# A change to a kernel

A Trainium2 kernel in raw Bass. Each change is traced through the code before it is run; then its result is given, and at the end why.

## The inputs

From the reference program:

~~~python
kernel_name = 'mk_lm_tower_d1_tok_ids512_r4_189e75'
~~~

The reference program's inputs, by name, type and shape:

~~~text
x: int32 [128, 128]
L0_tok_weight: float32 [12500, 128]
L0_tok_num_value: int32 [12500]
L0_tok_is_num: bool [12500]
L0_attn_Wq: float32 [128, 512]
L0_attn_Wkv: float32 [128, 1024]
L0_attn_scale: float32 [8]
L0_attn_mix_pre: float32 [8, 8]
L0_attn_mix_post: float32 [8, 8]
L0_attn_Wout: float32 [512, 128]
L0_attn_bout: float32 [128]
L0_ffn_Wr_sp: float32 [128, 8]
L0_ffn_br_sp: float32 [8]
L0_ffn_Wr_fq: float32 [128, 8]
L0_ffn_br_fq: float32 [8]
L0_ffn_Ws1: float32 [128, 512]
L0_ffn_bs1: float32 [512]
L0_ffn_Ws2: float32 [512, 128]
L0_ffn_bs2: float32 [128]
L0_ffn_W1_sp: float32 [8, 128, 512]
L0_ffn_b1_sp: float32 [8, 512]
L0_ffn_W2_sp: float32 [8, 512, 128]
L0_ffn_b2_sp: float32 [8, 128]
L0_ffn_W1_fq: float32 [8, 128, 512]
L0_ffn_b1_fq: float32 [8, 512]
L0_ffn_W2_fq: float32 [8, 512, 128]
L0_ffn_b2_fq: float32 [8, 128]
~~~

## The kernel

This version passes the check below. Parts that the changes do not touch are left out, as marked.

~~~python
from contextlib import ExitStack
import concourse.bass as bass
from concourse import mybir
F32 = mybir.dt.float32
F32R = mybir.dt.float32r
BF16 = mybir.dt.bfloat16
I32 = mybir.dt.int32
U8 = mybir.dt.uint8
ALU = mybir.AluOpType
ACT = mybir.ActivationFunctionType
X_AXIS = mybir.AxisListType.X
P = 128
VOCAB, D = 12500, 128
B, N = 128, 128
TILES = B * N // P
H, DH = 8, 64
HD = H * DH
HC = HD // P
# ... lines 19 to 37 left out
RING = EACH
BATCH = 8
LATE = TILES - 2 * BATCH
VR = VOCAB // P
REST = VOCAB - VR * P
VS = VR + 1
VC = 8
CHUNKS = -(-VS // VC)
# ... lines 46 to 56 left out
class Chain:
    def __init__(self, eng, sem):
        self.eng, self.sem, self.n, self.at = eng, sem, 0, None
    def inc(self, ins):
        self.n += 1
        ins.then_inc(self.sem, 1)
    def wait(self, apart=False):
        if self.at is None:
            self.eng.wait_ge(self.sem, self.n)
        else:
            i, first, per, before = self.at
            self.eng.wait_ge(self.sem, i * per + (self.n - first * per))
            if apart:
                self.eng.nop(nofuse=True)
    def __call__(self, ins):
        self.inc(ins)
        self.wait()
    def enter(self, i, first, per):
        self.at = (i, first, per, self.n)
    def leave(self, rounds):
        _, _, per, before = self.at
        assert self.n - before == per, (self.n - before, per)
        self.n = before + per * rounds
        self.at = None
def pipelined(eng, step, body, first, last, lead, end, chain=None, per=0):
    for t in range(-lead, first * body):
        step(0, t)
    with eng.Fori(first, last) as i:
# ... lines 85 to 88 left out
        if chain:
            chain.leave(last - first)
    for t in range(last * body, end):
        step(0, t)
def build(nc, x, weight, num_value, is_num, Wq, Wkv, scale, mix_pre, mix_post, Wout, bout,
# ... lines 94 to 97 left out
    answered = [nc.dram_tensor(f"answered_{b}", (ROWS, D), F32).ap() for b in ("sp", "fq")]
    with ExitStack() as whole:
        def keep(name, shape, dt=F32):
            return whole.enter_context(nc.sbuf_tensor(name, shape, dt))
        ident = keep("ident", [P, P])
        h_sb = keep("h_sb", [P, TILES * D])
        ids = keep("ids", [P, B], I32)
        slots = keep("slots", [P, TILES * BANKS], I32)
        gates = keep("gates", [P, TILES * BANKS])
        x2 = [keep(f"x2_{k}", [P, D]) for k in range(16)]
        to_row = [keep(f"to_row{k}", [P, BATCH * BANKS], I32) for k in range(2)]
# ... lines 109 to 111 left out
        first.loaded, first.s_hi, first.s_lo = (whole.enter_context(nc.semaphore(n)) for n in ("w_loaded", "w_hi", "w_lo"))
        with ExitStack() as s:
# ... lines 114 to 119 left out
            off_diag = s.enter_context(nc.sbuf_tensor("off_diag", [P, N], I32))
            setup(nc, x, weight, num_value, is_num, Wq, Wkv, scale, mix_pre, mix_post, Wout,
                  bout, Wr_sp, br_sp, Wr_fq, br_fq, table, sent, ident, ids, mats, masked, off_diag, h_sb, zeros, C)
            attention(nc, banks[0], banks[2], first, C, table, sent, ident, h_sb, ids, slots,
                      gates, norm2, x2, to_row, mats, masked, off_diag, zeros, s_zeroed)
        acc = keep("acc", [P, TILES * D])
        rows = [keep(f"rows{k}", [P, 2, D]) for k in range(RING)]
        s_in = [whole.enter_context(nc.semaphore(f"in{k}")) for k in range(RING)]
        for which in range(3):
            feed_forward(nc, which, banks, first, bs2, sent, x2, to_row, answered, ident, h_sb, slots, gates, norm2, acc,
                         rows, s_in, out.rearrange("b n d -> (b n) d"))
class RouterConstants:
    def __init__(self, sb):
# ... lines 133 to 136 left out
        self.rank, self.rank_i = sb("rank", [P, E]), sb("rank_i", [P, E], I32)
# ... lines 138 to 143 left out
        self.w1, self.w2 = sb(f"w1_{k}", [P, FF]), sb(f"w2_{k}", [P, FC, D])
        self.w1_hi, self.w1_lo = sb(f"w1_hi{k}", [P, FF], F32R), sb(f"w1_lo{k}", [P, FF], F32R)
        self.b1_c, self.b2_b = sb(f"b1_{k}", [P, FC]), sb(f"b2_{k}", [P, D])
def load_expert(sp, weights, e, slot, sem):
    W1, b1, W2, b2 = weights
    if len(W1.shape) == 3:
        W1, b1, W2, b2 = (t[bass.ds(e, 1)] for t in weights)
        src = (W1.rearrange("o d f -> (o d) f"), b1.rearrange("o (c p) -> p (o c)", p=P),
               W2.rearrange("o (c p) d -> p (o c) d", p=P), b2.to_broadcast([P, D]))
    else:
        src = (W1, b1.rearrange("(c p) -> p c", p=P), W2.rearrange("(c p) d -> p c d", p=P),
               b2.rearrange("(o d) -> o d", o=1).to_broadcast([P, D]))
    for dst, one in zip((slot.w1[:, :], slot.b1_c[:, :], slot.w2[:, :, :], slot.b2_b[:, :]), src):
        sp.dma_start(dst, one, allow_slow_non_contiguous=True).then_inc(sem, 16)
def split_expert(nc, dve, slot, s_hi, s_lo, count):
    nc.vector.tensor_copy(slot.w1_hi[:, :], slot.w1[:, :]).then_inc(s_hi, 1)
    dve.wait_ge(s_hi, count)
    nc.vector.tensor_tensor(slot.w1_lo[:, :], slot.w1[:, :], slot.w1_hi[:, :].bitcast(F32), ALU.subtract).then_inc(s_lo, 1)
# ... lines 162 to 167 stand in the diff
        return slice(c * CH, c * CH + rows_of(c) * D)
    with ExitStack() as s:
        def sb(name, shape, dt=F32):
            return s.enter_context(nc.sbuf_tensor(name, shape, dt))
        def pb(name, width):
# ... lines 173 to 184 stand in the diff
        turns = [sb(f"turns{k}", [P, CH]) for k in range(2)]
        angle = [sb(f"angle{k}", [P, CH]) for k in range(3)]
        wq = sb("wq", [P, HD])
        wkv = sb("wkv", [P, 2 * HD])
# ... lines 189 to 200 stand in the diff
        idx_i = sb("idx_i", [P, N], I32)
        idx_f = sb("idx_f", [P, N])
        ps_a = [pb(f"ps_a{k}", CH) for k in range(2)]
        ps_m = pb("ps_m", H * D)
        ps_t = pb("ps_t", 512)
        ps_c = pb("ps_c", 512)
        names = ("made", "num", "num_f", "numT", "numT_out", "angle", "whole", "reduced", "clamped", "sine", "done", "put",
                 "weights", "wT", "wT_out", "coef", "coefd", "coef_out", "mixed", "M", "hi", "lo")
        S = {n: sem("s_" + n) for n in names}
        s_row = [sem(f"s_row{k}") for k in range(4)]
        w_main = weight[0:P * VR, :].rearrange("(p r) d -> p (r d)", p=P)
        t_main = table[0:P * VR, :].rearrange("(p r) d -> p (r d)", p=P)
        block = s.enter_context(nc.Block())
        LAST_COL = slice(VR * D, VS * D)
        made = {}
        @block.gpsimd
        def _(pool):
# ... lines 218 to 235 stand in the diff
            link(nc.gpsimd.memset(minus[:, :], MASK_VAL))
            link.inc(nc.gpsimd.affine_select(out=off_diag[:, :], in_=off_diag[:, :], compare_op=ALU.not_equal, fill=0,
                                             base=0, pattern=[[-1, P]], channel_multiplier=1))
            link(nc.gpsimd.affine_select(out=head_of[:, :], in_=head_of[:, :], compare_op=ALU.is_ge, fill=0.0,
                                         base=0, pattern=[[1, HD]], channel_multiplier=-DH))
            link.inc(nc.gpsimd.affine_select(out=head_of[:, :], in_=head_of[:, :], compare_op=ALU.is_ge, fill=0.0,
                                             base=DH - 1, pattern=[[-1, HD]], channel_multiplier=DH))
            made["head_of"] = link.n
            def clamp(c):
                a = angle[c % 3][:, 0:rows_of(c) * D]
                pool.wait_ge(S["reduced"], c + 1)
                nc.gpsimd.tensor_scalar(a, a, PI_BELOW, -PI_BELOW, ALU.min, ALU.max).then_inc(S["clamped"], 1)
# ... lines 248 to 267 stand in the diff
                    for m in (*C.mv1, *C.mv2):
                        link.inc(nc.gpsimd.memset(m[:, :, :], 1.0))
                    link.inc(nc.gpsimd.iota(C.rank_i[:, :], [[-1, E]], base=E, channel_multiplier=0))
                    made["rank_i"] = link.n
                if c == 1:
                    link.wait()
                    link.inc(nc.gpsimd.affine_select(out=C.tri[:, :], in_=C.tri[:, :], compare_op=ALU.is_ge, fill=0.0,
                                                     base=0, pattern=[[1, P]], channel_multiplier=-1))
            link(nc.gpsimd.memset(zeros[:, :], 0.0))
        @block.sync
        def _(sp):
            sp.dma_start(num_i[:, 0:VR], num_value[0:P * VR].rearrange("(p r) -> p r", p=P)).then_inc(S["num"], 16)
            sp.dma_start(isn[:, 0:VR], is_num[0:P * VR].rearrange("(p r) -> p r", p=P)).then_inc(S["num"], 16)
            sp.wait_ge(S["made"], made["pads"])
            sp.dma_start(num_i[0:REST, VR:VS], num_value[P * VR:VOCAB].rearrange("(p o) -> p o", o=1)).then_inc(S["num"], 16)
            sp.dma_start(rest_isn[0:REST, 0:1], is_num[P * VR:VOCAB].rearrange("(p o) -> p o", o=1)).then_inc(S["num"], 16)
# ... lines 284 to 290 stand in the diff
                need(sp, s_row[c % 4], 16 * (c // 4))
                sp.dma_start(h_sb[:, cols(c)], w_main[:, cols(c)]).then_inc(s_row[c % 4], 16)
            one = slice((CHUNKS - 1) * CH, VR * D)
            sp.wait_ge(s_row[(CHUNKS - 1) % 4], 16 * ((CHUNKS - 1) // 4))
            sp.dma_start(h_sb[:, one], w_main[:, one]).then_inc(s_row[(CHUNKS - 1) % 4], 16)
            sp.dma_start(h_sb[0:REST, LAST_COL], weight[P * VR:VOCAB, :]).then_inc(s_row[(CHUNKS - 1) % 4], 16)
            for dst, src in ((C.wr[:, 0:E], Wr_sp), (C.wr[:, E:RE], Wr_fq),
                             (C.br_b[:, 0:E], br_sp.rearrange("(o e) -> o e", o=1).to_broadcast([P, E])),
                             (C.br_b[:, E:RE], br_fq.rearrange("(o e) -> o e", o=1).to_broadcast([P, E])),
                             (C.bout_b[:, :], bout.rearrange("(o e) -> o e", o=1).to_broadcast([P, D]))):
                sp.dma_start(dst, src).then_inc(S["put"], 16)
            for c in range(CHUNKS - 1):
                sp.wait_ge(S["done"], c + 1)
                sp.dma_start(t_main[:, cols(c)], h_sb[:, cols(c)]).then_inc(S["put"], 16)
            sp.wait_ge(S["done"], CHUNKS)
            sp.dma_start(t_main[:, one], h_sb[:, one]).then_inc(S["put"], 16)
            sp.dma_start(table[P * VR:VOCAB, :], h_sb[0:REST, LAST_COL]).then_inc(S["put"], 16)
            sp.wait_ge(S["put"], 16 * (5 + CHUNKS + 1))
# ... lines 309 to 319 stand in the diff
                need(act, S["reduced"], c - 1)
                t = turns[c % 2][:, 0:w]
                nc.scalar.activation(t, ps_a[c % 2][:, 0:w], ACT.Copy, bias=ROUND, scale=INV_TWO_PI).then_inc(S["whole"], 1)
                act.wait_ge(S["whole"], 2 * c + 1)
                nc.scalar.activation(t, t, ACT.Copy, bias=-ROUND).then_inc(S["whole"], 1)
            def sines(c):
# ... lines 326 to 373 stand in the diff
                    src = wq[:, c * P:(c + 1) * P] if k == 0 else wkv[:, (k - 1) * HD + c * P:(k - 1) * HD + (c + 1) * P]
                    ins = nc.tensor.transpose(ps_t[:, c * P:(c + 1) * P], src, ident[:, :])
                ins.then_inc(S["wT"], 1)
            def coefficients():
# ... lines 378 to 388 stand in the diff
                w = c // HC
                if c == HC:
                    pe.wait_ge(S["lo"], 1)
                if c == 0:
                    pe.wait_ge(S["wT_out"], 2)
                if c == HC:
                    pe.wait_ge(S["wT_out"], 3)
                pe.wait_ge(S["mixed"], c + 1)
                for half in range(2):
                    at = slice(half * 512, (half + 1) * 512)
                    ins = nc.tensor.matmul(ps_m[:, at], (wkT, wvT)[w][:, c % HC, :], mixed[:, c, at],
# ... lines 400 to 420 stand in the diff
            link(nc.vector.tensor_scalar(hi, q, 4097.0, None, ALU.mult))
            link(nc.vector.tensor_tensor(lo, hi, q, ALU.subtract))
            link(nc.vector.tensor_tensor(hi, hi, lo, ALU.subtract))
# ... lines 424 to 436 stand in the diff
                dve.wait_ge(S["whole"], 2 * c + 2)
                link(nc.vector.scalar_tensor_tensor(a, t, -TWO_PI_HI, a, ALU.mult, ALU.add))
                nc.vector.scalar_tensor_tensor(out, t, -TWO_PI_LO, a, ALU.mult, ALU.add).then_inc(S["reduced"], 1)
            def put_sines(c):
                n = rows_of(c)
                dve.wait_ge(s_row[c % 4], 16 * (c // 4 + 1 + (c == CHUNKS - 1)))
                dve.wait_ge(S["sine"], c + 1)
                nc.vector.copy_predicated(h_sb[:, cols(c)].rearrange("p (r d) -> p r d", r=n),
                                          mask[:, c * VC:c * VC + n].unsqueeze(2).to_broadcast([P, n, D]),
                                          angle[c % 3][:, 0:n * D].rearrange("p (r d) -> p r d", r=n)).then_inc(S["done"], 1)
            def low(w):
                dve.wait_ge(S["hi"], w + 1)
                nc.vector.tensor_tensor(mats["MN"[w] + "_lo"][:, :], ps_m[:, :], mats["MN"[w] + "_hi"][:, :].bitcast(F32),
                                        ALU.subtract).then_inc(S["lo"], 1)
            for c in range(CHUNKS):
# ... lines 452 to 463 stand in the diff
            low(1)
            link.wait()
def send(nc, sent, x2, to_row, t, b, sem):
    c = (t % BATCH) * BANKS + b
    nc.gpsimd.indirect_dma_start(
        sent[b], bass.IndirectOffsetOnAxis(ap=to_row[(t // BATCH) % 2][:, c:c + 1], axis=0),
        x2[t % 16][:, :], None, bounds_check=ROWS - 1, oob_is_err=False).then_inc(sem, 16)
def attention(nc, bank, shared, first, C, table, sent, ident, h_sb, ids, slots, gates, norm2,
              x2, to_row, mats, masked, off_diag, zeros, s_zeroed):
    BODY, FIRST, LAST, LEAD, END = 16, 2, 7, 12, TILES + 20
    GROUPS, QUADS = TILES // 2, TILES // 4
    LOGIT_COL, CUM_COL = D, D + BATCH * RE
    with ExitStack() as s:
        def sb(name, shape, dt=F32):
            return s.enter_context(nc.sbuf_tensor(name, shape, dt))
        def pb(name, cols):
            return s.enter_context(nc.psum_tensor(name, [P, cols], F32))
        def sem(name):
            return s.enter_context(nc.semaphore(name))
        chosen, carry, rank, mv1, mv2, var = C.chosen, C.carry, C.rank, C.mv1, C.mv2, C.var
        got = [sb(f"got{k}", [P, D]) for k in range(8)]
        gi = [sb(f"gi{k}", [P, 4], I32) for k in range(2)]
# ... lines 486 to 524 left out
        S = {n: sem("a_" + n) for n in names}
# ... lines 526 to 545 left out
        def _(sp):
            load_expert(sp, bank, 0, first, first.loaded)
            W1, b1, W2, _ = shared
            for dst, src in ((ws1[:, :], W1), (ws2[:, :, :], W2.rearrange("(c p) d -> p c d", p=P)),
                             (bs1_c[:, :], b1.rearrange("(c p) -> p c", p=P))):
                sp.dma_start(dst, src, allow_slow_non_contiguous=True).then_inc(S["head_w"], 16)
# ... lines 552 to 557 left out
        def _(pool):
            link = Chain(pool, S["pchain"])
            def step(i, k):
                j = k % 4
                if live(i, k - 2):
                    need(pool, S["rtot"], tile(i, k - 1))
                    need(pool, S["turned"], tile(i, k - 3))
                    nc.gpsimd.tensor_tensor(prob[k % 2][:, :].rearrange("p (g j) -> p g j", g=H),
                                            expd[k % 2][:, :].rearrange("p (g j) -> p g j", g=H),
                                            rtotal[k % 2][:, :].unsqueeze(2).to_broadcast([P, H, N]),
                                            ALU.mult).then_inc(S["normed"], 1)
# ... lines 569 to 581 left out
                if live(i, k + 7):
                    pool.wait_ge(s_got[(k + 7) % 8], landed(i, k + 7))
                    nc.gpsimd.tensor_tensor(h_sb[:, bass.ds(tile(i, k + 7) * D, D)], got[(k + 7) % 8][:, :],
                                            C.bout_b[:, :], ALU.add).then_inc(S["resid"], 1)
                if j == 0 and (live(i, k + 4) or live(i, k - 8)):
# ... lines 587 to 595 left out
                    link.inc(nc.gpsimd.tensor_scalar(var[:, 0:4], m1[:, :, 1], 1.0, EPS, ALU.mult, ALU.add))
                    link(nc.gpsimd.tensor_scalar(var[:, 4:8], m2[:, :, 1], 1.0, EPS, ALU.mult, ALU.add))
# ... lines 598 to 610 left out
        def _(pe):
            def step(i, k):
# ... lines 613 to 629 left out
                if live(i, k):
# ... lines 631 to 633 left out
                    cols = slice(b * N, (b + 1) * N)
                    hi, lo = xT_hi[:, m % 4, cols], xT_lo[:, m % 4, cols]
                    for n, (lhs, rhs) in enumerate(((hi, w_hi), (hi, w_lo), (lo, w_hi))):
# ... lines 637 to 641 left out
                if live(i, k - 3):
                    need(pe, S["normed"], tile(i, k - 2))
                    need(pe, S["u_out"], tile(i, k - 3))
                    for g in range(H):
                        mm = nc.tensor.transpose(ps_ut[:, g * N:(g + 1) * N], prob[(k - 3) % 2][:, g * N:(g + 1) * N], ident[:, :])
                    mm.then_inc(S["turned"], 1)
                if k % 2 and live(i, k + 3):
# ... lines 649 to 652 left out
                    for b in range(2):
                        mm = nc.tensor.transpose(ps_x[:, b * N:(b + 1) * N], x1[((k + 3) // 2) % 2][:, b * D:(b + 1) * D], ident[:, :])
# ... lines 655 to 679 left out
                if live(i, k - 3):
                    m, b = (k - 3) // 2, (k - 3) % 2
                    need(pe, S["turn_out"], tile(i, k - 2))
                    cols = slice(b * N, (b + 1) * N)
                    hi, lo = xT_hi[:, m % 4, cols], xT_lo[:, m % 4, cols]
                    for n, (lhs, rhs) in enumerate(((hi, "N_hi"), (hi, "N_lo"), (lo, "N_hi"))):
# ... lines 686 to 689 left out
                if j == 2 and live(i, k - 10):
                    need(pe, S["x2"], group(i, k - 10) + 2)
                    need(pe, S["xlo"], group(i, k + 2) + 1, GROUPS)
                    for b in range(4):
                        mm = nc.tensor.transpose(ps_x[:, b * N:(b + 1) * N], x2[(k - 10 + b) % 16][:, :], ident[:, :])
                    mm.then_inc(S["x2_turned"], 1)
                for n in head_stages(i, k):
                    if n < HEAD:
# ... lines 698 to 700 left out
                        for b in range(2):
                            c = (n % 2) * 512 + b * P
                            mm = nc.tensor.transpose(ps_ut[:, c:c + P], x1[n % 2][:, b * D:(b + 1) * D], ident[:, :])
# ... lines 704 to 726 left out
        def _(act):
            def step(i, k):
                j = k % 4
                def exps(heads):
                    for g in heads:
                        ins = nc.scalar.activation(expd[(k - 1) % 2][:, g * N:(g + 1) * N],
# ... lines 733 to 735 left out
                    return ins
                if live(i, k - 4):
                    need(act, S["u_made"], tile(i, k - 3))
                    need(act, S["pv"], tile(i, k - 5))
                    nc.scalar.activation(u[k % 2][:, :], ps_ut[:, :], ACT.Copy).then_inc(S["u_out"], 1)
                if j == 3 and live(i, k - 11):
# ... lines 742 to 744 left out
                    nc.scalar.activation(x2T[:, :], ps_x[:, :], ACT.Copy).then_inc(S["x2T"], 1)
# ... lines 746 to 749 left out
                if live(i, k - 3):
                    need(act, S["turned"], tile(i, k - 2))
                    need(act, S["pv"], tile(i, k - 4))
                    nc.scalar.activation(probT[(k - 3) % 2][:, :], ps_ut[:, :], ACT.Copy).then_inc(S["turn_out"], 1)
                if live(i, 2 * (k // 2 + 1)):
                    m = k // 2 + 1
                    for q in (2 * (k % 2), 2 * (k % 2) + 1):
                        need(act, S["w_made"], group(i, 2 * m) * 4 + q + 1)
                        need(act, S["scored"], tile(i, 2 * m) - 2)
                        nc.scalar.activation(w_hi[m % 2][:, :, 2 * q:2 * q + 2, :].rearrange("p b g j -> p g b j"),
                                             ps_w[q % 2][:, :].rearrange("p (g b j) -> p g b j", g=2, b=2),
                                             ACT.Copy).then_inc(S["w_hi"], 1)
                if k % 2 and live(i, k + 3):
# ... lines 763 to 765 left out
                    nc.scalar.activation(xT_hi[:, ((k + 3) // 2) % 4, :], ps_x[:, 0:2 * N], ACT.Copy).then_inc(S["xhi"], 1)
# ... lines 767 to 771 left out
                for n in head_stages(i, k):
                    if n < HEAD:
                        act.wait_ge(S["head_turned"], n + 1)
                        need(act, S["head_up"], n - 3)
                        nc.scalar.activation(xT_hi[:, n % 4, :], ps_ut[:, (n % 2) * 512:(n % 2) * 512 + GROUP],
                                             ACT.Copy).then_inc(S["head_xhi"], 1)
                    if 0 <= n - 1 < HEAD:
# ... lines 779 to 782 left out
                        for f in range(FC):
                            ins = nc.scalar.activation(hidden(expd[m % 2], f), hidden(ps_s, f), ACT.Gelu, bias=bs1_c[:, f:f + 1])
                        ins.then_inc(S["head_gelu"], 1)
            pipelined(act, step, BODY, FIRST, LAST, LEAD, END)
        @block.vector
        def _(dve):
# ... lines 789 to 791 left out
            def over_experts(t):
                return t[:, :].unsqueeze(2).to_broadcast([P, BATCH * BANKS, E])
            def step(i, k):
# ... lines 795 to 799 left out
                if j == 0 and live(i, k - 12):
                    c = (k - 12) % BATCH * RE
                    need(dve, S["logit"], quad(i, k - 12) + 1)
                    nc.vector.tensor_tensor(logits[:, c:c + 4 * RE].rearrange("p (t e) -> p t e", t=4),
                                            ps_o[:, LOGIT_COL + c:LOGIT_COL + c + 4 * RE].rearrange("p (t e) -> p t e", t=4),
                                            C.br_b[:, :].unsqueeze(1).to_broadcast([P, 4, RE]), ALU.add).then_inc(S["logit_out"], 1)
                if k % BATCH == 2 and live(i, k - 18):
                    need(dve, S["cum"], batch(i, k - 18) + 1)
                    nc.vector.tensor_tensor(counts[:, :].rearrange("p (t e) -> p t e", e=RE),
                                            ps_o[:, CUM_COL:CUM_COL + (BATCH + 1) * RE].rearrange("p (t e) -> p t e", e=RE),
                                            carry[:, :].unsqueeze(1).to_broadcast([P, BATCH + 1, RE]), ALU.add).then_inc(S["cum_out"], 1)
                route = iter(router(i, k))
                if live(i, k):
                    need(dve, S["scored"], tile(i, k + 1))
                    need_apart(dve, S["expd"], tile(i, k - 1))
                    nc.vector.copy_predicated(masked[k % 2][:, :].rearrange("p (g j) -> p g j", g=H),
                                              off_diag[:, :].unsqueeze(1).to_broadcast([P, H, N]),
# ... lines 817 to 823 left out
                if live(i, 2 * (k // 2 + 1)):
                    m = k // 2 + 1
                    for q in (2 * (k % 2), 2 * (k % 2) + 1):
                        need(dve, S["w_hi"], group(i, 2 * m) * 4 + q + 1)
                        dst, hi = (w[m % 2][:, :, 2 * q:2 * q + 2, :].rearrange("p b g j -> p g b j") for w in (w_lo, w_hi))
                        nc.vector.tensor_tensor(dst, ps_w[q % 2][:, :].rearrange("p (g b j) -> p g b j", g=2, b=2),
                                                hi.bitcast(F32), ALU.subtract).then_inc(S["w_lo"], 1)
                next(route, None)
                if j in (1, 2) and live(i, k - 8 - (j == 1)):
# ... lines 833 to 836 left out
                    for b in range(2):
# ... lines 838 to 840 left out
                        ins = nc.vector.tensor_scalar(x2[t % 16][:, :], h_sb[:, bass.ds(tile(i, t) * D, D)], mean, rs,
                                                      ALU.subtract, ALU.mult)
                    ins.then_inc(S["x2"], 1)
# ... lines 844 to 848 left out
                if k % 2 == 0 and live(i, k + 4):
                    need(dve, S["rstd"], quad(i, k) + 2)
                    need(dve, S["x_turned"], group(i, k + 2))
                    for b in range(2):
# ... lines 853 to 855 left out
                        ins = nc.vector.tensor_scalar(x1[((k + 4) // 2) % 2][:, b * D:(b + 1) * D], got[t % 8][:, :], mean, rs,
                                                      ALU.subtract, ALU.mult)
                    ins.then_inc(S["x_made"], 1)
# ... lines 859 to 861 left out
                if live(i, k - 4):
# ... lines 863 to 865 left out
                    nc.vector.tensor_tensor(hk, ps_o[:, 0:D], hk, ALU.add).then_inc(S["h1"], 1)
                if live(i, k + 8):
                    link.wait(apart=True)
                    ins = nc.vector.bn_aggr(mv1[((k + 8) // 4) % 2][:, k % 4, :], stat[j][:, :])
                    if j == 3:
                        ins.then_inc(S["stat1"], 1)
                    else:
                        link.inc(ins)
# ... lines 874 to 876 left out
                if k % 2 and live(i, k + 3):
                    need(dve, S["xhi"], group(i, k + 3) + 1)
                    c = ((k + 3) // 2) % 4
                    nc.vector.tensor_tensor(xT_lo[:, c, :], ps_x[:, 0:2 * N], xT_hi[:, c, :].bitcast(F32), ALU.subtract).then_inc(S["xlo"], 1)
                if live(i, k - 4):
                    link.wait(apart=True)
                    ins = nc.vector.bn_aggr(mv2[((k - 4) // 4) % 2][:, k % 4, :], stat[4 + j][:, :])
                    if j == 3:
                        ins.then_inc(S["stat2"], 1)
                    else:
                        link.inc(ins)
                for _ in route:
                    pass
                def head_norm(n):
                    need(dve, S["head_turned"], n - 1)
                    for b in range(2):
                        t = 2 * n + b
                        ins = nc.vector.tensor_scalar(x1[n % 2][:, b * D:(b + 1) * D], h_sb[:, t * D:(t + 1) * D],
                                                      norm2[:, 2 * t:2 * t + 1], norm2[:, 2 * t + 1:2 * t + 2],
                                                      ALU.subtract, ALU.mult)
                    ins.then_inc(S["head_made"], 1)
# ... lines 898 to 900 left out
                for n in head_stages(i, k):
                    if n == 0:
# ... lines 903 to 908 left out
                        link.inc(nc.vector.tensor_tensor(ws1_lo, w, ws1_hi.bitcast(F32), ALU.subtract))
                    if n + 1 < HEAD:
                        head_norm(n + 1)
                    if n < HEAD:
                        dve.wait_ge(S["head_xhi"], n + 1)
                        nc.vector.tensor_tensor(xT_lo[:, n % 4, :], ps_ut[:, (n % 2) * 512:(n % 2) * 512 + GROUP],
                                                xT_hi[:, n % 4, :].bitcast(F32), ALU.subtract).then_inc(S["head_xlo"], 1)
                    if 0 <= n - 2 < HEAD:
# ... lines 917 to 919 left out
                        nc.vector.tensor_tensor(h, ps_w[m % 2][:, 0:GROUP], h, ALU.add).then_inc(S["head_out"], 1)
            def router(i, k):
                at = k % BATCH
                if not live(i, k - 16 - at):
                    return
                if at == 0:
# ... lines 926 to 928 left out
                    link.wait()
                    link.inc(nc.vector.tensor_tensor(by_expert(work2), by_expert(logits), over_experts(top), ALU.is_equal))
                    nc.vector.tensor_tensor(by_expert(work), by_expert(logits), over_experts(top), ALU.subtract).then_inc(S["gate_in"], 1)
                    yield
                    link.wait()
                    link.inc(nc.vector.tensor_tensor(by_expert(work2), by_expert(work2),
                                                     rank[:, :].unsqueeze(1).to_broadcast([P, BATCH * BANKS, E]), ALU.mult))
                if at == 1:
                    link.wait()
                    link.inc(nc.vector.tensor_reduce(key[:, :], by_expert(work2), X_AXIS, ALU.max))
                    yield
                    link.wait()
                    nc.vector.tensor_tensor(by_expert(chosen)[:, 0:BATCH * BANKS, :], rank[:, :].unsqueeze(1).to_broadcast([P, BATCH * BANKS, E]),
                                            over_experts(key), ALU.is_equal).then_inc(S["chosen"], 1)
                if at == 2:
# ... lines 944 to 947 left out
                    link.wait()
# ... lines 949 to 953 left out
                if at == 3:
                    link.wait()
# ... lines 956 to 958 left out
                    link.wait()
# ... lines 960 to 964 left out
                    link.wait()
                    link.inc(nc.vector.tensor_copy(slots[:, bass.ds(c, BATCH * BANKS)], slot[:, :]))
                    nc.vector.tensor_tensor(to_row[((k - 19) // BATCH) % 2][:, :], slot[:, :], over[:, :], ALU.add).then_inc(S["routed"], 1)
            pipelined(dve, step, BODY, FIRST, LAST, LEAD, END, link, VCHAIN)
            link.wait()
def feed_forward(nc, which, banks, first, bs2, sent, x2, to_row, answered, ident, h_sb, slots, gates, norm2, acc,
# ... lines 971 to 980 left out
    with ExitStack() as s:
        def sb(n, shape, dt=F32):
            return s.enter_context(nc.sbuf_tensor(f"{name}_{n}", shape, dt))
        def sem(n):
            return s.enter_context(nc.semaphore(f"{name}_{n}"))
# ... lines 986 to 994 left out
        ps_h = [s.enter_context(nc.psum_tensor(f"{name}_ps_h{k}", [P, FC, G], F32)) for k in range(2)]
        ps_o = [s.enter_context(nc.psum_tensor(f"{name}_ps_o{k}", [P, 512], F32)) for k in range(2)]
        S = {n: sem(n) for n in ("turned", "xhi", "xlo", "up", "gelu", "down", "out")}
        S.update({n: sem(n) for n in (("index", "added", "late"), ("index", "added"), ("index", "rows", "part"))[which]})
# ... lines 999 to 1038 left out
        def _(sp):
            if which == 0:
                sp.dma_start(part[0][:, 0, :], bs2.rearrange("(o d) -> o d", o=1).to_broadcast([P, D])).then_inc(S["index"], 16)
            def step(i, k):
# ... lines 1043 to 1051 left out
                if routed and live(i, a) and not (which == 1 and isinstance(i, int) and group(i, a) < 4):
                    need(sp, S["turned"], group(i, a) - RING + 1)
                    sp.dma_start(rows[a % RING][:, :, :], dram_rows(sent[which], i, a)).then_inc(s_in[a % RING], 16)
                if which == 0 and isinstance(i, int) and 0 <= group(i, a) - GROUPS < 4:
                    sp.wait_ge(S["turned"], group(i, a) - RING + 1)
                    sp.wait_ge(S["late"], 16 * (TILES - LATE))
                    sp.dma_start(rows[a % RING][:, :, :], dram_rows(sent[1], i, a - GROUPS)).then_inc(s_in[a % RING], 16)
                if live(i, k - 1):
                    need(sp, S["out"], group(i, k))
                    dst = dram_rows(answered[which], i, k - 1) if routed else dram_rows(out, i, k - 1)
                    sp.dma_start(dst, res[(k - 1) % 2][:, :, :]).then_inc(s_put[(k - 1) % 2], 16)
# ... lines 1063 to 1072 left out
        def _(pe):
            def step(i, k):
# ... lines 1075 to 1084 left out
                if live(i, k):
# ... lines 1086 to 1089 left out
                    for f in range(FC):
                        hi, lo = slot[w].w1_hi[:, f * P:(f + 1) * P], slot[w].w1_lo[:, f * P:(f + 1) * P]
# ... lines 1092 to 1106 left out
        def _(act):
            def step(i, k):
                if live(i, k + 1):
# ... lines 1110 to 1112 left out
                    nc.scalar.activation(xT_hi[c][:, :], ps_x[c][:, 0:G], ACT.Copy).then_inc(S["xhi"], 1)
                if live(i, k):
# ... lines 1115 to 1117 left out
                    for f in range(FC):
                        ins = nc.scalar.activation(hid[c][:, f, :], ps_h[c][:, f, :], ACT.Gelu, bias=slot[side(k)].b1_c[:, f:f + 1])
                    ins.then_inc(S["gelu"], 1)
            pipelined(act, step, BODY, FIRST, LAST, 4, GROUPS + 2)
        @block.vector
        def _(dve):
            def step(i, k):
# ... lines 1125 to 1129 left out
                if not routed and live(i, k + 2):
                    need(dve, S["turned"], group(i, k) + 1)
                    for b in range(2):
                        t = tile(i, 2 * (k + 2) + b)
                        ins = nc.vector.tensor_scalar(rows[k % 2][:, b, :], h_sb[:, bass.ds(t * D, D)],
                                                      norm2[:, bass.ds(t * 2, 1)], norm2[:, bass.ds(t * 2 + 1, 1)],
                                                      ALU.subtract, ALU.mult)
                    ins.then_inc(S["rows"], 1)
                if live(i, k + 1):
                    c = (k + 1) % 2
                    need(dve, S["xhi"], group(i, k) + 2)
                    nc.vector.tensor_tensor(xT_lo[c][:, :], ps_x[c][:, 0:G], xT_hi[c][:, :].bitcast(F32), ALU.subtract).then_inc(S["xlo"], 1)
                if which == 1 and live(i, k - 1):
                    for t in gathered(k - 1):
# ... lines 1144 to 1146 left out
                        nc.vector.scalar_tensor_tensor(a, back[t % 8][:, :], gates[:, bass.ds(n * 2, 1)], a,
                                                       ALU.mult, ALU.add).then_inc(S["added"], 1)
                if live(i, k - 1):
                    c = (k - 1) % 2
                    if which == 2:
                        need(dve, S["out"], group(i, k) - 2)
                        for b in range(2):
# ... lines 1154 to 1156 left out
                            ins = nc.vector.scalar_tensor_tensor(part[c][:, b, :], back[t % 8][:, :], gates[:, bass.ds(n * 2 + 1, 1)],
                                                                 acc[:, bass.ds(n * D, D)], ALU.mult, ALU.add)
                        ins.then_inc(S["part"], 1)
# ... lines 1160 to 1166 left out
                    nc.vector.tensor_tensor(res[c][:, :, :], ps_o[c][:, 0:G].rearrange("p (b d) -> p b d", b=2), plus,
                                            ALU.add).then_inc(S["out"], 1)
                if head_tile(i, k - 2):
# ... lines 1170 to 1172 left out
                    nc.vector.scalar_tensor_tensor(one_out[:, :], one_back[:, :], gates[:, bass.ds(t * 2 + 1, 1)],
                                                   acc[:, bass.ds(t * D, D)], ALU.mult, ALU.add).then_inc(S["one_out"], 1)
# ... lines 1175 to 1185 left out
        def _(pool):
            if which == 0:
                pool.wait_ge(S["index"], 16)
                per = TILES // 16
                with pool.Fori(0, 16) as i:
                    at = bass.ds(i * (per * D), per * D)
                    nc.gpsimd.tensor_tensor(acc[:, at].rearrange("p (t d) -> p t d", t=per),
                                            h_sb[:, at].rearrange("p (t d) -> p t d", t=per),
                                            part[0][:, 0, :].unsqueeze(1).to_broadcast([P, per, D]), ALU.add).then_inc(S["added"], 1)
# ... lines 1195 to 1237 left out
~~~

## The check

Each version is built for the chip and then run in the instruction-level simulator with its race detector on. The run must end, and the outputs must be finite and agree with the reference within bounds. A version can fail by a data race, a semaphore race, a deadlock, NaN or inf, wrong values, a read of memory that it has not written, or a refusal by the build. The simulator fills memory that was never written with NaN and refuses most reads of bytes that still belong to an earlier tile. The race detector takes semaphore waits and drains, with what follows from them, as order. Queue order serves between TensorE's matmuls and transposes, except in the row-tile case below; on another engine it does not order a compute instruction's write after an earlier compute instruction's read, whatever the distance. It also counts as data races, when nothing orders them, two engines on one PSUM bank and 32-partition quadrant, reads included; two matmuls from different row tiles of one tiling mode into one bank and quadrant; and two Pool instructions in which different Q7 cores both read or both write the same 16 partitions, the cores being counted from each operand's start partition. A wait on an engine's compute instruction covers its earlier compute instructions. Most reads of SBUF or PSUM bytes last written under another tensor's name are refused, padding included.

## Change 1, to the kernel above

~~~diff
--- before.py
+++ after.py
@@ -162,6 +162,7 @@
 def setup(nc, x, weight, num_value, is_num, Wq, Wkv, scale, mix_pre, mix_post, Wout,
           bout, Wr_sp, br_sp, Wr_fq, br_fq, table, sent, ident, ids, mats, masked, off_diag, h_sb, zeros, C):
     CH = VC * D
+    KR = 2 * VC
     def rows_of(c):
         return VC if c < CHUNKS - 1 else VS - VC * (CHUNKS - 1)
     def cols(c):
@@ -173,12 +174,13 @@
             return s.enter_context(nc.psum_tensor(name, [P, width], F32))
         def sem(name):
             return s.enter_context(nc.semaphore(name))
-        freq_i = sb("freq_i", [VC, CH], I32)
-        freq = sb("freq", [VC, CH])
+        freq_i = sb("freq_i", [KR, CH], I32)
+        freq = sb("freq", [KR, CH], F32R)
         num_i = sb("num_i", [P, VS], I32)
         num_f = sb("num_f", [P, VS])
         part = sb("part", [P, 4, VS])
-        numT = sb("numT", [VC, CHUNKS * P])
+        num_hl = sb("num_hl", [P, CHUNKS, VC, 2], F32R)
+        numT = sb("numT", [KR, CHUNKS * P], F32R)
         isn = sb("isn", [P, VR + 3], U8)
         rest_isn = sb("rest_isn", [P, 4], U8)
         mask = sb("mask", [P, VS], I32)
@@ -189,12 +191,11 @@
         wkT = sb("wkT", [P, HC, P])
         wvT = sb("wvT", [P, HC, P])
         mix_src = sb("mix_src", [P, 2 * HC, P])
-        mix_co = sb("mix_co", [P, 2 * HC, H])
+        mix_co = sb("mix_co", [P, HC, 2, H])
         mixed = sb("mixed", [P, 2 * HC, H * D])
         pre = sb("pre", [H, H])
-        spre = sb("spre", [H, H])
+        mixes = sb("mixes", [H, 2, H])
         sc = sb("sc", [H, 1])
-        postT = sb("postT", [H, H])
         head_of = sb("head_of", [H, HD])
         minus = sb("minus", [H, P])
         diag = sb("diag", [P, H])
@@ -218,18 +219,19 @@
             link = Chain(pool, S["made"])
             link.inc(nc.gpsimd.memset(num_i[:, VR:VS], 0))
             link.inc(nc.gpsimd.memset(rest_isn[:, :], 0))
+            link.inc(nc.gpsimd.memset(num_hl[:, CHUNKS - 1, :, :].rearrange("p r s -> p (r s)").bitcast(F32), 0.0))
             made["pads"] = link.n
             link(nc.gpsimd.memset(ident[:, :], 0.0))
             link.inc(nc.gpsimd.affine_select(out=ident[:, :], in_=ident[:, :], compare_op=ALU.not_equal, fill=1.0,
                                     base=0, pattern=[[-1, P]], channel_multiplier=1))
             made["ident"] = link.n
-            link(nc.gpsimd.iota(freq_i[:, :].rearrange("q (r d) -> q r d", r=VC), [[0, VC], [1, D]], base=1, channel_multiplier=0))
-            link(nc.gpsimd.tensor_copy(freq[:, :], freq_i[:, :]))
-            link(nc.gpsimd.affine_select(out=freq[:, :].rearrange("q (r d) -> q r d", r=VC), in_=freq[:, :].rearrange("q (r d) -> q r d", r=VC),
-                                         compare_op=ALU.is_ge, fill=0.0, base=0, pattern=[[1, VC], [0, D]], channel_multiplier=-1))
-            link.inc(nc.gpsimd.affine_select(out=freq[:, :].rearrange("q (r d) -> q r d", r=VC), in_=freq[:, :].rearrange("q (r d) -> q r d", r=VC),
-                                    compare_op=ALU.is_ge, fill=0.0, base=0, pattern=[[-1, VC], [0, D]],
-                                             channel_multiplier=1))
+            rows = freq_i[:, :].rearrange("q (r d) -> q r d", r=VC)
+            link(nc.gpsimd.iota(rows, [[0, VC], [1, D]], base=1, channel_multiplier=0))
+            link(nc.gpsimd.affine_select(out=rows, in_=rows, compare_op=ALU.is_ge, fill=0, base=1,
+                                         pattern=[[2, VC], [0, D]], channel_multiplier=-1))
+            link(nc.gpsimd.affine_select(out=rows, in_=rows, compare_op=ALU.is_ge, fill=0, base=0,
+                                         pattern=[[-2, VC], [0, D]], channel_multiplier=1))
+            link.inc(nc.gpsimd.tensor_copy(freq[:, :], freq_i[:, :]))
             made["freq"] = link.n
             link.inc(nc.gpsimd.memset(off_diag[:, :], 1))
             link.inc(nc.gpsimd.memset(head_of[:, :], 1.0))
@@ -248,20 +250,19 @@
             def mix(c):
                 nc.gpsimd.tensor_tensor(mixed[:, c, :].rearrange("p (g d) -> p g d", g=H),
                                         mix_src[:, c, :].unsqueeze(1).to_broadcast([P, H, D]),
-                                        mix_co[:, c, :].unsqueeze(2).to_broadcast([P, H, D]), ALU.mult).then_inc(S["mixed"], 1)
+                                        mix_co[:, c % HC, c // HC, :].unsqueeze(2).to_broadcast([P, H, D]), ALU.mult).then_inc(S["mixed"], 1)
             def prefill(k):
                 link.inc(nc.gpsimd.tensor_copy(masked[k][:, :].rearrange("p (g j) -> p g j", g=H),
                                                diag[:, :].unsqueeze(2).to_broadcast([P, H, N])))
             for c in range(CHUNKS):
                 clamp(c)
-                if c == 2:
+                if c == 3:
                     pool.wait_ge(S["coef_out"], 2)
                     pool.wait_ge(S["wT_out"], 1)
-                if 2 <= c < 2 + 2 * HC:
-                    mix(c - 2)
-                if c == 2 + 2 * HC:
-                    prefill(0)
-                    prefill(1)
+                if 3 <= c < 3 + 2 * HC:
+                    mix(c - 3)
+                if c in (3 + 2 * HC, 4 + 2 * HC):
+                    prefill(c - 3 - 2 * HC)
                 if c == 0:
                     for t, value in ((C.power, -0.5), (C.ones, 1.0), (C.tri, 1.0), (C.carry, 0.0), (C.chosen, 0.0), (C.var, 1.0)):
                         link.inc(nc.gpsimd.memset(t[:, :], value))
@@ -284,7 +285,7 @@
             sp.dma_start(h_sb[:, cols(0)], w_main[:, cols(0)]).then_inc(s_row[0], 16)
             for dst, src in ((wq[:, :], Wq), (wkv[:, :], Wkv),
                              (mix_src[:, HC:2 * HC, :], Wout.rearrange("(c p) n -> p c n", p=P)),
-                             (pre[:, :], mix_pre), (postT[:, :], mix_post.rearrange("h g -> g h")),
+                             (pre[:, :], mix_pre), (mixes[:, 1, :], mix_post.rearrange("h g -> g h")),
                              (sc[:, :], scale.rearrange("(h o) -> h o", o=1)), (idx_i[:, :], x)):
                 sp.dma_start(dst, src, allow_slow_non_contiguous=True).then_inc(S["weights"], 16)
             for c in range(1, CHUNKS - 1):
@@ -309,11 +310,11 @@
         @block.scalar
         def _(act):
             act.wait_ge(S["numT"], 1)
-            nc.scalar.activation(numT[:, 0:2 * P], ps_t[0:VC, 0:2 * P], ACT.Copy).then_inc(S["numT_out"], 1)
-            act.wait_ge(S["numT"], 2)
-            nc.scalar.activation(numT[:, 2 * P:10 * P], ps_m[0:VC, :], ACT.Copy).then_inc(S["numT_out"], 1)
-            nc.scalar.activation(numT[:, 10 * P:12 * P], ps_c[0:VC, 0:2 * P], ACT.Copy).then_inc(S["numT_out"], 1)
-            nc.scalar.activation(numT[0:2, 12 * P:13 * P], ps_c[0:2, 2 * P:3 * P], ACT.Copy).then_inc(S["numT_out"], 1)
+            nc.scalar.activation(numT[:, 0:4 * P], ps_t[0:KR, :], ACT.Copy).then_inc(S["numT_out"], 1)
+            def rest_of_numbers():
+                act.wait_ge(S["numT"], 2)
+                nc.scalar.activation(numT[:, 4 * P:12 * P], ps_m[0:KR, :], ACT.Copy).then_inc(S["numT_out"], 1)
+                nc.scalar.activation(numT[:, 12 * P:13 * P], ps_c[0:KR, 0:P], ACT.Copy).then_inc(S["numT_out"], 1)
             def whole_turns(c):
                 w = rows_of(c) * D
                 act.wait_ge(S["angle"], c + 1)
@@ -326,48 +327,49 @@
                 a = angle[c % 3][:, 0:rows_of(c) * D]
                 act.wait_ge(S["clamped"], c + 1)
                 nc.scalar.activation(a, a, ACT.Sin).then_inc(S["sine"], 1)
-            for c in range(CHUNKS + 1):
+            for c in range(CHUNKS + 2):
                 if c < CHUNKS:
                     whole_turns(c)
-                if c:
-                    sines(c - 1)
-                if 1 <= c <= 3:
-                    act.wait_ge(S["wT"], c)
-                    dst = (mix_src[:, 0:HC, :], wkT[:, :, :], wvT[:, :, :])[c - 1]
-                    nc.scalar.activation(dst.rearrange("p c n -> p (c n)"), ps_t[:, :], ACT.Copy).then_inc(S["wT_out"], 1)
                 if c == 1:
+                    rest_of_numbers()
+                if c >= 2:
+                    sines(c - 2)
+                if c == 2:
+                    act.wait_ge(S["wT"], 1)
+                    nc.scalar.activation(mix_src[:, 0:HC, :].rearrange("p c n -> p (c n)"), ps_t[:, :], ACT.Copy).then_inc(S["wT_out"], 1)
+                if c == 3:
                     act.wait_ge(S["coefd"], 1)
-                    nc.scalar.activation(mix_co[:, :, :].rearrange("p c h -> p (c h)"), ps_c[:, 0:2 * HC * H], ACT.Copy).then_inc(S["coef_out"], 1)
+                    nc.scalar.activation(mix_co[:, :, :, :].rearrange("p c w h -> p (c w h)"), ps_c[:, 0:2 * HC * H], ACT.Copy).then_inc(S["coef_out"], 1)
                     nc.scalar.activation(diag[:, :], ps_c[:, 128:128 + H], ACT.Copy).then_inc(S["coef_out"], 1)
+                if c in (4, 5):
+                    act.wait_ge(S["wT"], c - 2)
+                    nc.scalar.activation((wkT, wvT)[c - 4][:, :, :].rearrange("p c n -> p (c n)"), ps_t[:, :], ACT.Copy).then_inc(S["wT_out"], 1)
                 for w in range(2):
-                    if c == (8, CHUNKS)[w]:
+                    if c == (10, CHUNKS + 1)[w]:
                         act.wait_ge(S["M"], w + 1)
                         nc.scalar.activation(mats["MN"[w] + "_hi"][:, :], ps_m[:, :], ACT.Copy).then_inc(S["hi"], 1)
         @block.tensor
         def _(pe):
             pe.wait_ge(S["made"], made["ident"])
-            pe.wait_ge(S["num_f"], 1)
-            for c in range(CHUNKS):
-                n = rows_of(c)
-                dst = (ps_t[0:n, c * P:(c + 1) * P] if c < 2 else ps_m[0:n, (c - 2) * P:(c - 1) * P] if c < 10
-                       else ps_c[0:n, (c - 10) * P:(c - 9) * P])
-                ins = nc.tensor.matmul(dst, num_f[:, c * VC:c * VC + n], ident[:, :], start=True, stop=True)
-                if c in (1, CHUNKS - 1):
-                    ins.then_inc(S["numT"], 1)
+            pe.wait_ge(S["num_f"], 2)
+            def number_rows(c):
+                dst = (ps_t[0:KR, c * P:(c + 1) * P] if c < 4 else ps_m[0:KR, (c - 4) * P:(c - 3) * P] if c < 12
+                       else ps_c[0:KR, 0:P])
+                return nc.tensor.transpose(dst, num_hl[:, c, :, :].rearrange("p r s -> p (r s)").bitcast(F32), ident[:, :])
             def angles(c):
                 n = rows_of(c)
                 pe.wait_ge(S["made"], made["freq"])
-                pe.wait_ge(S["numT_out"], 1 if c < 2 else 4)
+                pe.wait_ge(S["numT_out"], 1 if c < 4 else 3)
                 need(pe, S["reduced"], c - 1)
                 for at in range(0, n * D, 512):
                     w = min(512, n * D - at)
-                    ins = nc.tensor.matmul(ps_a[c % 2][:, at:at + w], numT[0:n, c * P:(c + 1) * P], freq[0:n, at:at + w],
+                    ins = nc.tensor.matmul(ps_a[c % 2][:, at:at + w], numT[:, c * P:(c + 1) * P], freq[:, at:at + w],
                                            start=True, stop=True)
                 ins.then_inc(S["angle"], 1)
             def turn(k):
                 if k == 0:
                     pe.wait_ge(S["weights"], 16 * 7)
-                    pe.wait_ge(S["numT_out"], 4)
+                    pe.wait_ge(S["numT_out"], 3)
                 else:
                     pe.wait_ge(S["wT_out"], k)
                 for c in range(HC):
@@ -378,11 +380,11 @@
                 pe.wait_ge(S["made"], made["head_of"])
                 pe.wait_ge(S["coef"], 2)
                 pe.wait_ge(S["weights"], 16 * 7)
-                pe.wait_ge(S["numT_out"], 4)
+                pe.wait_ge(S["numT_out"], 3)
                 for c in range(HC):
                     head = head_of[:, c * P:(c + 1) * P]
-                    nc.tensor.matmul(ps_c[:, c * H:(c + 1) * H], head, spre[:, :], start=True, stop=True)
-                    nc.tensor.matmul(ps_c[:, (HC + c) * H:(HC + c + 1) * H], head, postT[:, :], start=True, stop=True)
+                    nc.tensor.matmul(ps_c[:, c * 2 * H:(c + 1) * 2 * H], head, mixes[:, :, :].rearrange("h w g -> h (w g)"),
+                                     start=True, stop=True)
                 nc.tensor.matmul(ps_c[:, 128:128 + H], minus[:, :], pre[:, :], start=True, stop=True)
                 nc.tensor.transpose(ps_c[:, 256:384], idx_f[:, :], ident[:, :]).then_inc(S["coefd"], 1)
             def product(c):
@@ -400,21 +402,32 @@
                                            start=(c % HC == 0), stop=(c % HC == HC - 1))
                 if c % HC == HC - 1:
                     ins.then_inc(S["M"], 1)
-            for c in range(CHUNKS):
+            for c in range(4):
+                ins = number_rows(c)
+            ins.then_inc(S["numT"], 1)
+            angles(0)
+            angles(1)
+            for c in range(4, CHUNKS):
+                ins = number_rows(c)
+            ins.then_inc(S["numT"], 1)
+            turn(0)
+            for c in range(2, CHUNKS):
                 angles(c)
-                if c == 1:
-                    turn(0)
+                if c == 2:
                     coefficients()
-                if c in (2, 3):
-                    turn(c - 1)
-                if 4 <= c < 4 + HC:
-                    product(c - 4)
-                if c >= 9:
-                    product(HC + c - 9)
+                if c in (3, 4):
+                    turn(c - 2)
+                if 5 <= c < 5 + HC:
+                    product(c - 5)
+                if c == 11:
+                    product(HC)
+            for c in range(HC + 1, 2 * HC):
+                product(c)
         @block.vector
         def _(dve):
             link = Chain(dve, sem("s_link"))
             dve.wait_ge(S["num"], 64)
+            dve.wait_ge(S["made"], made["pads"])
             value, q, hi, lo = (part[:, n, :] for n in range(4))
             link(nc.vector.tensor_copy(value, num_i[:, :]))
             link(nc.vector.tensor_scalar(q, value, 0.001, None, ALU.mult))
@@ -424,13 +437,24 @@
             link(nc.vector.tensor_tensor(lo, q, hi, ALU.subtract))
             link(nc.vector.scalar_tensor_tensor(hi, hi, -1000.0, value, ALU.mult, ALU.add))
             link(nc.vector.scalar_tensor_tensor(lo, lo, -1000.0, hi, ALU.mult, ALU.add))
-            nc.vector.scalar_tensor_tensor(num_f[:, :], lo, 0.001, q, ALU.mult, ALU.add).then_inc(S["num_f"], 1)
+            link(nc.vector.scalar_tensor_tensor(num_f[:, :], lo, 0.001, q, ALU.mult, ALU.add))
+            last = VS - VC * (CHUNKS - 1)
+            for part_of, whole in ((slice(0, CHUNKS - 1), slice(0, VC)), (slice(CHUNKS - 1, CHUNKS), slice(0, last))):
+                n = VC if part_of.start == 0 else last
+                src = num_f[:, part_of.start * VC:part_of.start * VC + (part_of.stop - part_of.start) * n].rearrange("p (c r) -> p c r", r=n)
+                link.inc(nc.vector.tensor_copy(num_hl[:, part_of, whole, 0], src))
+            link.wait()
+            for part_of, whole in ((slice(0, CHUNKS - 1), slice(0, VC)), (slice(CHUNKS - 1, CHUNKS), slice(0, last))):
+                n = VC if part_of.start == 0 else last
+                src = num_f[:, part_of.start * VC:part_of.start * VC + (part_of.stop - part_of.start) * n].rearrange("p (c r) -> p c r", r=n)
+                nc.vector.tensor_tensor(num_hl[:, part_of, whole, 1], src, num_hl[:, part_of, whole, 0].bitcast(F32),
+                                        ALU.subtract).then_inc(S["num_f"], 1)
             link.inc(nc.vector.tensor_copy(mask[:, 0:VR], isn[:, 0:VR]))
             link.inc(nc.vector.tensor_copy(mask[:, VR:VS], rest_isn[:, 0:1]))
             link.wait()
             dve.wait_ge(S["weights"], 16 * 7)
             nc.vector.tensor_copy(idx_f[:, :], idx_i[:, :]).then_inc(S["coef"], 1)
-            nc.vector.tensor_scalar(spre[:, :], pre[:, :], sc[:, 0:1], None, ALU.mult).then_inc(S["coef"], 1)
+            nc.vector.tensor_scalar(mixes[:, 0, :], pre[:, :], sc[:, 0:1], None, ALU.mult).then_inc(S["coef"], 1)
             def reduce(c):
                 w = rows_of(c) * D
                 a, t, out = ps_a[c % 2][:, 0:w], turns[c % 2][:, 0:w], angle[c % 3][:, 0:w]
@@ -452,12 +476,12 @@
                 reduce(c)
                 if c >= 2:
                     put_sines(c - 2)
-                if c == 2:
-                    dve.wait_ge(S["coefd"], 1)
+                if c == 6:
+                    dve.wait_ge(S["coef_out"], 2)
                     link.inc(nc.vector.tensor_copy(ids[:, :], ps_c[:, 256:384]))
                     dve.wait_ge(S["made"], made["rank_i"])
                     link.inc(nc.vector.tensor_copy(C.rank[:, :], C.rank_i[:, :]))
-                if c == 9:
+                if c == 10:
                     low(0)
             put_sines(CHUNKS - 2)
             put_sines(CHUNKS - 1)
~~~

### Trace

1. Hunks in order.
- Adds `KR = 16`.
- `freq_i`, `freq`, `numT` go from 8 to 16 rows, the last two F32R. New `num_hl` is [P,13,8,2] F32R.
- `mix_co` becomes [P,HC,2,H]. `mixes` replaces `spre` and `postT`.
- Pool: a third pad memset, `freq` masked as integers, `mix` indexing, mixes from c=3, prefills at 11 and 12.
- Sync: `mix_post` goes to `mixes[:, 1, :]`.
- ACT: `numT_out` now counts 3, `sines` one trip later, PSUM copies moved to c=2..5, `hi` at 10 and 14.
- PE: transposes in two batches, F32R angles, joined coefficient matmul, shifted turns and products.
- DVE: waits `made["pads"]`, writes the hi/lo split, copies `ids` at c=6, `low(0)` at c=10.

2. Constants. VR=97, REST=84, VS=98, CHUNKS=13, rows_of(12)=2, HC=4. `num_hl` adds 13·8·2·4 = 832 bytes per partition. The wider partition counts cost nothing, and `mixes` takes the 64 bytes of its two predecessors. The growth is small.

3. Are all bytes of `num_hl` written before PE reads them? Chunks 0..11 take `num_f[:, 0:96]` as (12,8). Chunk 12 takes `num_f[:, 96:98]` as (1,2). The other 12 elements of chunk 12 are zero from Pool. DVE overwrites four of the sixteen, so the memset must come first: `dve.wait_ge(S["made"], made["pads"])` with pads=3 orders it. PE waits for `made["ident"]`, a later value of the same Pool chain, and for `num_f` ≥ 2. The two hi copies sit behind `link.wait()` before the lo subtractions, and both subtractions increment `num_f`. `link(...)` around the `num_f` write closes the read after it.

4. Does the hi/lo layout match `freq`? The merged column is q = 2r+s. The first select keeps 1+2r−q ≥ 0 and the second keeps q−2r ≥ 0, so q is 2r or 2r+1. Kept values are d+1 ≤ 128. In chunk 12 only r=0,1 columns are used; rows q ≥ 4 of `freq` are zero there and the matching `numT` rows are zero too, so no NaN enters. Each Pool step has a chained wait, and PE waits for `made["freq"]`, taken after the final copy.

5. Precision: lo is the residual after rounding hi and is rounded again when written F32R. The multipliers are small integers and the sum is fp32. If F32R holds about half the mantissa, hi+lo restores the number to about one fp32 ulp. The existing kernel splits operands this way, but the Trainium skill does not say the width. No sign of wrong values follows.

6. Transposes and banks. `number_rows` 0..3 fill `ps_t` columns 0..511; 4..11 fill `ps_m` 0..1023; 12 fills `ps_c` 0..127. Each writes partitions 0..15. Input, identity and output are all fp32, so the format agrees with the skill's PSUM page on transposes writing the input dtype. ACT copies `ps_t` after `numT` 1, and `ps_m` and `ps_c` after `numT` 2. The full `numT` is 4P+8P+P = 13P columns. `numT_out` therefore ends at 3, matching every changed wait.

7. Could the two-batch start deadlock? PE: rows 0..3, angles(0) and angles(1) on `numT_out` 1, rows 4..12, turn(0) on `numT_out` 3. ACT: first copy, whole_turns(0), whole_turns(1) on `angle` 2, then `rest_of_numbers` on `numT` 2. PE reaches `numT` 2 with no need of ACT after the first copy, and angles(1) needs `reduced` 0. The cycle does not exist. turn(0) overwrites `ps_t` only after all ACT number copies.

8. Turns. ACT at c=2 waits `wT` 1 and gives `wT_out` 1. PE at c=3 runs turn(1), needing `wT_out` 1. ACT at c=4 waits `wT` 2 and gives 2; PE issued angles(4) before turn(2), so whole_turns(4) is not blocked. turn(2) then needs 2. ACT at c=5 waits `wT` 3 behind angles(5), which PE issues straight after turn(2). It completes.

9. Coefficients. Matmul c writes 16 columns at 16c: eight scaled pre, eight post. ACT copies 64 columns into (c,w,h), and `mix` reads `[c % HC, c // HC]`, the same pairing as before. `mixes` half 0 is written by DVE (`coef` 2), half 1 by DMA (`weights` 112); PE waits both. Seven DMAs remain on `weights`. `ps_c` is rewritten only after `numT_out` 3. DVE reads `ps_c` for `ids` after `coef_out` 2, so after both ACT reads: no same-bank overlap, and PE never writes `ps_c` again.

10. Mixes and products. Pool at c=3 waits `coef_out` 2 and `wT_out` 1, produced by ACT at c=3 and c=2. ACT at c=3 needs clamped 2 for sines(1), from an earlier Pool trip. product(0) at PE c=5 needs `mixed` 1; product(3) at c=8 needs `mixed` 4, which Pool makes at c=6 with `reduced` 7. angles(8) is already issued then. `M` 1 is set at c=8.

11. `ps_m` reuse. ACT c=10 waits `M` 1 and writes `M_hi`; DVE c=10 runs `low(0)` on `hi` 1. PE at c=11 issues angles(11) (needs `reduced` 10), then product(4) waiting `lo` 1. DVE reaches `low(0)` after reduce(10), before it needs angle 12. product(4) then needs `mixed` 5 from Pool c=7. angles(12) needs `reduced` 11, already available. Products 5..7 follow, `mixed` 8 coming at Pool c=10.

12. End of the sine pipeline. ACT trips 13 and 14 give sines(11) and sines(12); then `M` 2 and `hi` 2. DVE's put_sines(11), put_sines(12), low(1) wait in that same order. A middle trip: DVE c=7 runs reduce(7), then put_sines(5) on `sine` 6, which ACT gives at c=7 after whole_turns(7). Is `angle[c % 3]` safe? put_sines(c−3) still precedes reduce(c), and the DVE schedule for it is unchanged.

13. Prefills at 11 and 12 write masks 0 and 1 from `diag`, covered by `coef_out` 2. The final Pool link waits for both.

14. Build legality. The new F32R matmul has both operands F32R, written by an ACT copy and a Pool copy with F32R output. `num_hl[..., 0].bitcast(F32)` keeps element size, though its last step is 2. Integer affine_select already serves `off_diag`. Whether a Pool copy to F32R or the stride-2 bitcast is refused is not shown by any printed line.

15. Weighing: no fault was found. The riskiest new access is chunk 12 of `num_hl`, shared by Pool and DVE and read whole by PE; DVE's added `made["pads"]` wait closes it. The riskiest schedule is product(4) over `ps_m`, closed by `pe.wait_ge(S["lo"], 1)`. The forecast is a pass, with a remainder for F32R build rules.

Verdict before the run: it passes the check (chance of passing: 84 in 100).

### Result

The version passed the check. It also gave the right result on a Trainium2 chip.

## Why change 1 passed

A near version failed with a data race:

~~~text
PsumBankConflict: PSUM bank conflict (core 0): Activation READ(ps_c) and the earlier DVE READ(ps_c) both use PSUM bank 7, partitions 0-31, and nothing orders them: the earlier instruction is DVE instruction #25 and engine Activation is only synchronized with DVE instructions through #21.
Prior Instruction I-488 : DVE TensorCopy wait:S[s_coefd]>=1 out=[dt.int32@ids_set:[[128, 128], [1, 128]]] in=[dt.float32@ps_c_set+256:[[512, 128], [1, 128]]]  update:S[s_link]++1
Current Instruction I-230 : ACT Activation wait:S[s_coefd]>=1 out=[dt.float32@mix_co_set:[[64, 128], [1, 64]]] in=[dt.float32@ps_c_set:[[512, 128], [1, 64]], 0, 1, 0] func=ActivationFunctionType.Copy  update:S[s_coef_out]++1
~~~

From that version to this one:

~~~diff
--- before.py
+++ after.py
@@ -477,6 +477,6 @@
                 if c >= 2:
                     put_sines(c - 2)
-                if c == 2:
-                    dve.wait_ge(S["coefd"], 1)
+                if c == 6:
+                    dve.wait_ge(S["coef_out"], 2)
                     link.inc(nc.vector.tensor_copy(ids[:, :], ps_c[:, 256:384]))
                     dve.wait_ge(S["made"], made["rank_i"])
~~~

The most fragile place is `ps_c`. One transpose puts the token indices at `ps_c[:, 256:384]`, beside the coefficients that ACT copies from columns 0 to 63 and 128 to 135. The change moves those ACT copies from trip 1 to trip 3. DVE's copy into `ids` now waits `dve.wait_ge(S["coef_out"], 2)` at c=6, so both ACT reads are complete.

The near version kept `if c == 2` with `dve.wait_ge(S["coefd"], 1)`. Its message pairs DVE I-488 with ACT I-230. Both wait for `s_coefd` ≥ 1 and read bank 7, partitions 0-31, with nothing between them.

The earlier passing kernel had the same DVE lines, but ACT copied at c=1. DVE's `reduce(2)` waited `S["whole"]` ≥ 6, which ACT reaches only in trip 2, after those copies. With the copies at trip 3, that cover is gone. At c=6 `reduce(6)` waits `whole` ≥ 14 and would also cover them; no run with only one of the two lines changed is shown.

The deciding rule is that two engines may not touch one PSUM bank and quadrant together, reads included. The check and message state it; the Trainium skill's PSUM page also reports wrong data from ScalarE-read with VectorE-read.

The trace in hindsight. The forecast was right. Step 9 decided the real risk: `ids` is read after `coef_out` 2, hence after both ACT reads, and PE does not write `ps_c` again. Step 15 ranked chunk 12 and `ps_m` as riskier and did not name this pair. Recounted: 832 bytes for `num_hl`, `numT_out` ending at 3, `weights` at 112, `hi` at ACT trips 10 and 14. Steps 5 and 14 left F32R width and build rules open. The pass settles that the build accepts those operands and that the values agree; the right result on the chip was reported separately.

To carry over. When a PSUM read moves to a later trip on one engine, check every other engine's read of that bank, even at disjoint columns: an order that came only through a pipeline wait such as `S["whole"]` may no longer cover it.
